# A change to a kernel

A Trainium2 kernel in raw Bass. Each change is traced through the code before it is run; then its result is given, and at the end why.

## The inputs

From the reference program:

~~~python
kernel_name = 'mk_adj_ffn_d1_adj_r2_be3e5a'
~~~

The reference program's inputs, by name, type and shape:

~~~text
x: float32 [3327, 256]
adj: float32 [3327, 3327]
L0_gnn_Wks: float32 [8, 256, 64]
L0_gnn_Wqs: float32 [8, 256, 64]
L0_gnn_Wvs: float32 [8, 256, 64]
L0_gnn_Wo: float32 [8, 64, 256]
L0_ffn_gw1: float32 [256, 128]
L0_ffn_gb1: float32 [128]
L0_ffn_gw2: float32 [128, 8]
L0_ffn_gb2: float32 [8]
L0_ffn_we1: float32 [8, 256, 512]
L0_ffn_be1: float32 [8, 512]
L0_ffn_we2: float32 [8, 512, 256]
L0_ffn_be2: float32 [8, 256]
~~~

## The kernel

This version passes the check below. Parts that the changes do not touch are left out, as marked.

~~~python
from contextlib import ExitStack
import concourse.bass as bass
from concourse import mybir
F32 = mybir.dt.float32
F16 = mybir.dt.float16
BF16 = mybir.dt.bfloat16
I32 = mybir.dt.int32
ALU = mybir.AluOpType
ACT = mybir.ActivationFunctionType
AX = mybir.AxisListType.X
P = 128
NODES = 3327
TILES = -(-NODES // P)
CHUNKS = TILES // 2
N = TILES * P
C = 2 * P
D = 256
KT = D // P
H, DK = 8, 64
PAIRS = H // 2
EPS = 1e-5
MASKED = 1e16
VW = 2 * DK + 1
E, HID = 8, 512
MT = HID // P
TOP = 2
BLOCKS = TOP * TILES + E
DEPTH = 4
assert BLOCKS % DEPTH == 0
TABLE = {"upper": P, "rows": P, "blocks": BLOCKS, "multiples": TILES, "uses": TOP * TILES, "row": 1, "spare": 1}
TABLES = sum(TABLE.values())
AT = H * DK // P
HI, LO = 0, 1
LOADS = ((0, 5), (5, 10), (10, CHUNKS))
GROUPS = [4, 3, 3, 3, 3, 3, 3, 4]
FIRST = [sum(GROUPS[:g]) for g in range(len(GROUPS))]
NG = len(GROUPS)
assert sum(GROUPS) == TILES and NG % 2 == 0
MAXCOLS = 512
MAXBLOCKS = -(-N // MAXCOLS)
PIECE = 2 * N // H
WITH_GROUP = {6: (2, range(0, 1)), 7: (2, range(1, 3)), 8: (2, range(3, 5)), 1: (1, range(5, 7)),
              2: (1, range(7, 9)), 3: (1, range(9, 11)), 4: (1, range(11, 13)), 5: (1, range(13, 14))}
assert 2 * MAXBLOCKS == 14
POOL_GROUPS = (3,)
DVE_GROUPS = tuple(g for g in range(NG) if g not in POOL_GROUPS)
RING = 2 * MAXBLOCKS + 2
assert RING % 2 == 0
def by_twos(eng, body):
    with eng.Fori(0, CHUNKS // 2) as two:
        for i in range(2):
            body(two * 2 + i, i)
class Normalise:
    def __init__(self, sems, turned_in, src, stats, xT, half, small, rows_stored=None):
        self.s, self.turned_in, self.src, self.stats, self.xT = sems, turned_in, src, stats, xT
        self.xn, self.rows = half
# ... lines 57 to 59 left out
    def moments_of(self, v, loaded):
        s, work, std, stats = self.s, self.work, self.std, self.stats
        for (first, end), sem in loaded:
# ... lines 63 to 68 left out
        v.tensor_tensor(work[:, 1, :], m0, m1, ALU.add).then_inc(s["chain"], 1)
        v.tensor_tensor(work[:, 2, :], m0, m1, ALU.subtract).then_inc(s["chain"], 1)
        v.tensor_tensor(work[:, 3, :], q0, q1, ALU.add).then_inc(s["chain"], 1)
        v.wait_ge(s["chain"], 3)
        v.tensor_scalar(self.moments[:, :], work[:, 1, :], 0.5, None, ALU.mult).then_inc(s["chain"], 1)
        v.tensor_tensor(work[:, 4, :], work[:, 2, :], work[:, 2, :], ALU.mult).then_inc(s["chain"], 1)
        v.tensor_scalar(work[:, 0, :], work[:, 3, :], 1.0 / D, EPS, ALU.mult, ALU.add).then_inc(s["chain"], 1)
        v.wait_ge(s["chain"], 6)
        v.tensor_scalar(work[:, 1, :], work[:, 4, :], 0.25, None, ALU.mult).then_inc(s["chain"], 1)
        v.wait_ge(s["chain"], 7)
        v.tensor_tensor(work[:, 0, :], work[:, 0, :], work[:, 1, :], ALU.add).then_inc(s["moments"], 1)
# ... lines 80 to 94 left out
    def centre(self, v, c, i):
        v.wait_ge(self.s["xl"], c + 1)
        for u in range(2):
            v.tensor_scalar(self.xn[:, i, u, :], self.src[:, c * 2 + u, :], self.moments[:, bass.ds(c * 2 + u, 1)],
                            self.rstd[:, bass.ds(c * 2 + u, 1)], ALU.subtract, ALU.mult).then_inc(self.s["xn"], 1)
    def high(self, a, c, i):
        a.wait_ge(self.s["xn"], c * 2 + 2)
        a.wait_ge(self.turned_in[i], (c - i) * 8 + 16)
        if self.rows_stored:
            a.wait_ge(self.rows_stored[i], (c - i) * 8 + 16)
        a.activation(self.xh[:, i], self.xn[:, i], ACT.Copy).then_inc(self.s["xh"], 1)
    def low(self, v, c, i):
        v.wait_ge(self.s["xh"], c + 1)
        v.tensor_tensor(self.xl[:, i], self.xn[:, i], self.xh[:, i], ALU.subtract).then_inc(self.s["xl"], 1)
    def turn(self, sp, c, i):
        sp.wait_ge(self.s["xl"], c + 3)
# ... lines 111 to 115 left out
    def wait_turned(self, pe, c, i):
        pe.wait_ge(self.turned_in[i], (c - i) * 8 + 32)
def over_ahead(eng, prepare, use):
    for c in range(2):
        prepare(c, c)
# ... lines 121 to 127 left out
def project(nc, x, adj, w_qk, w_v, eye, q_dram, K, K2, V, spare):
    with ExitStack() as ctx:
        def sb(name, shape, dt):
            return ctx.enter_context(nc.sbuf_tensor(name, shape, dt))
        def ps(name, shape, dt):
            return ctx.enter_context(nc.psum_tensor(name, shape, dt))
        def sem(name):
            return ctx.enter_context(nc.semaphore(name))
# ... lines 136 to 159 left out
        stored = [[sem(f"{what}_stored{half}") for what in ("q_hi", "q_lo", "k_hi", "k_lo")] for half in range(2)]
# ... lines 161 to 163 left out
        def _(sp):
            for (first, end), loaded in zip(LOADS, x_loaded):
                tiles = slice(2 * first, 2 * end)
                sp.dma_start(x_all[:, tiles, :], x.rearrange("(t p) d -> p t d", p=P)[:, tiles, :]).then_inc(loaded, 16)
            sp.dma_start(wqk32, w_qk).then_inc(w_loaded, 16)
            sp.dma_start(wv32, w_v).then_inc(w_loaded, 16)
            for half in range(2):
                for done in stored[half]:
                    sp.sem_inc(done, 16)
            def store_chunk(c):
                for half in range(2):
                    pairs, heads = slice(half * 2, half * 2 + 2), slice(half * 4, half * 4 + 4)
                    sp.wait_ge(qk_free, c * PAIRS + half * 2 + 4)
                    for part in (HI, LO):
                        sp.dma_start(q_dram[part, pairs, :, c, :].rearrange("a d n -> d a n"),
                                     qk[0:DK, part, pairs, :]).then_inc(stored[half][part], 16)
                        sp.dma_start(K[part * DK:(part + 1) * DK, heads, bass.ds(c * C, C)],
                                     qk[DK:P, part, pairs, :].rearrange("d p (a n) -> d (p a) n", a=2)).then_inc(stored[half][2 + part], 16)
            normal.begin(sp)
            over_ahead(sp, lambda c, i: normal.turn(sp, c, i), lambda c, i: store_chunk(c))
            sp.wait_ge(norm["xn"], TILES)
            for c in range(H):
                sp.dma_start(spare[:, c * PIECE:(c + 1) * PIECE], adj[c]).then_inc(adj_in, 16)
            for half in range(2):
                for done in stored[half]:
                    sp.wait_ge(done, 16 * (1 + CHUNKS))
            sp.wait_ge(adj_in, 16 * H)
        @block.gpsimd
        def _(g):
            g.memset(K2[:, :, :], 0.0).then_inc(consts, 1)
            g.wait_ge(consts, 1)
            g.memset(K2[DK:DK + 1, :, :], 1.0).then_inc(consts, 1)
            g.wait_ge(consts, 2)
            g.memset(V[:, :, :, DK:DK + 1], 1.0).then_inc(consts, 1)
            g.wait_ge(consts, 3)
            g.wait_ge(w_hi, 1)
            g.tensor_tensor(wqk[:, LO], wqk32, wqk[:, HI], ALU.subtract).then_inc(w_lo, 1)
            g.tensor_tensor(wv[:, LO], wv32, wv[:, HI], ALU.subtract).then_inc(w_lo, 1)
        @block.vector
        def _(v):
            v.wait_ge(w_loaded, 32)
            v.tensor_scalar(wqk32[:, :, :, 0:DK], wqk32[:, :, :, 0:DK], DK ** -0.5, None, ALU.mult).then_inc(split_in, 1)
            normal.moments_of(v, list(zip(LOADS, x_loaded)))
            v.sem_inc(qk_free, 2)
            v.sem_inc(v_free, 2)
            def normalise(c, i):
                normal.centre(v, c, i)
                normal.low(v, c, i)
            def low_halves(c, i):
                for pair in range(PAIRS):
                    v.wait_ge(qk_hi, c * PAIRS + pair + 1)
                    v.tensor_tensor(qk[:, LO, pair, :], qk_ps[:, pair % 2, :], qk[:, HI, pair, :],
                                    ALU.subtract).then_inc(qk_free, 1)
                for u in range(2):
                    v.wait_ge(v_hi, c * 2 + u + 1)
                    v.tensor_tensor(V[:, c * 2 + u, :, DK + 1:VW],
                                    v_ps[:, u, :].rearrange("p (h d) -> p h d", h=H),
                                    V[:, c * 2 + u, :, 0:DK], ALU.subtract).then_inc(v_free, 1)
            over_ahead(v, normalise, low_halves)
        @block.scalar
        def _(a):
            a.wait_ge(split_in, 1)
            a.activation(wqk[:, HI], wqk32, ACT.Copy)
            a.activation(wv[:, HI], wv32, ACT.Copy).then_inc(w_hi, 1)
            normal.deviation(a)
            def high_halves(c, i):
                for pair in range(PAIRS):
                    a.wait_ge(qk_done, c * PAIRS + pair + 1)
                    for done in stored[pair // 2]:
                        a.wait_ge(done, 16 * (c + 1))
                    a.activation(qk[:, HI, pair, :], qk_ps[:, pair % 2, :], ACT.Copy).then_inc(qk_hi, 1)
                for u in range(2):
                    a.wait_ge(v_done, c * 2 + u + 1)
                    a.activation(V[:, c * 2 + u, :, 0:DK],
                                 v_ps[:, u, :].rearrange("p (h d) -> p h d", h=H), ACT.Copy).then_inc(v_hi, 1)
            over_ahead(a, lambda c, i: normal.high(a, c, i), high_halves)
        @block.tensor
        def _(pe):
            pe.wait_ge(w_lo, 2)
            def project_chunk(c, i):
                normal.wait_turned(pe, c, i)
                for pair in range(PAIRS):
                    pe.wait_ge(qk_free, c * PAIRS + pair + 1)
                    for i in range(2):
                        for n, (wp, xp, k) in enumerate((wp, xp, k) for k in range(KT)
                                                        for wp, xp in ((HI, HI), (HI, LO), (LO, HI))):
                            last = pe.matmul(qk_ps[:, pair % 2, i * C:(i + 1) * C], wqk[:, wp, k, 2 * pair + i, :],
                                             xT[:, bass.ds(c * 2, 2), xp, k, :],
                                             start=(n == 0), stop=(n == 3 * KT - 1))
                    last.then_inc(qk_done, 1)
                for u in range(2):
                    pe.wait_ge(v_free, c * 2 + u + 1)
                    for n, (wp, xp, k) in enumerate((wp, xp, k) for k in range(KT)
                                                    for wp, xp in ((HI, HI), (LO, HI), (HI, LO))):
                        last = pe.matmul(v_ps[:, u, :], xT[:, c * 2 + u, xp, k, :],
                                         wv[:, wp, k, :], start=(n == 0), stop=(n == 3 * KT - 1))
                    last.then_inc(v_done, 1)
            by_twos(pe, project_chunk)
            project_chunk(CHUNKS - 1, 0)
def attend(nc, adj, adj_t, eye, q_dram, K, K2, V, spare, att_dram):
    with ExitStack() as ctx:
        def sb(name, shape, dt):
            return ctx.enter_context(nc.sbuf_tensor(name, shape, dt))
        def ps(name, shape, dt):
            return ctx.enter_context(nc.psum_tensor(name, shape, dt))
        def sem(name):
            return ctx.enter_context(nc.semaphore(name))
        masks = [sb("mask0", [P, 2, 2 * N], BF16)[:, :, :],
                 spare[:, :].bitcast(BF16).rearrange("p (a n) -> p a n", a=2)]
        Q = sb("Q", [P, 2, H, C], F16)
        Q2 = sb("Q2", [P, 2, C], F16)
        prob = sb("prob", [P, 2, 4 * C], F32)
        prob_hl = sb("prob_hl", [P, 2, 2, 4 * C], F16)
        stage = sb("stage", [P, 2, PIECE], F32)
        out_sb = sb("out_sb", [P, 2, 2, VW], F32)
        att = sb("att", [P, 2, 2 * DK], F32)
        inv = sb("inv", [P, 2, 2], F32)
# ... lines 281 to 283 left out
        ident = sb("ident16", [P, P], F16)
        identb = sb("identb", [P, P], BF16)
        diag = sb("diag", [P, P], BF16)
        lift = sb("lift", [P, 1], F32)
        scores = ps("scores", [P, 2, 4 * C], F32)
        ring = ps("ring", [P, 2, MAXCOLS], F32)
        outp = ps("outp", [P, 2, 2, C], F32)
        eye_in, q_in, q2_in, k2_in = sem("eye_in"), sem("q_in"), [sem("q2_in0"), sem("q2_in1")], [sem("k2_in0"), sem("k2_in1")]
        const_v, const_a, const_p = sem("const_v"), sem("const_a"), sem("const_p")
        stage_in, piece_done = sem("stage_in"), sem("piece_done")
        turned_in = [sem(f"turned_in{i}") for i in range(H // 2)]
        diag_done = sem("diag_done")
        ring_full, ring_free = sem("ring_full"), sem("ring_free")
        rowmax_done, neg_done, row_done = sem("rowmax_done"), sem("neg_done"), sem("row_done")
        scores_done, probs_done, used = sem("scores_done"), sem("probs_done"), sem("used")
        lo_done, pool_lo_done = sem("lo_done"), sem("pool_lo_done")
        out_copied, inv_done, att_done, att_sum, stored = (sem("out_copied"), sem("inv_done"), sem("att_done"),
                                                           sem("att_sum"), sem("stored"))
        block = ctx.enter_context(nc.Block())
        def over_pairs(eng, pair_of_steps):
            def chunk(c, parity, last):
                with eng.Fori(0, PAIRS - 1) as pair:
                    pair_of_steps(c * H + pair * 2, c, pair, parity, parity, last)
                pair_of_steps(c * H + 2 * (PAIRS - 1), c, PAIRS - 1, parity, None if last else 1 - parity, last)
            with eng.Fori(0, CHUNKS // 2) as two:
                chunk(two * 2, 0, False)
                chunk(two * 2 + 1, 1, False)
            chunk(CHUNKS - 1, 0, True)
        def wait_low_half(eng, s, g):
            groups, done = (POOL_GROUPS, pool_lo_done) if g in POOL_GROUPS else (DVE_GROUPS, lo_done)
            eng.wait_ge(done, s * len(groups) + groups.index(g) + 3)
        @block.sync
        def _(sp):
            sp.dma_start(prob[:, 0, 0:P], eye).then_inc(eye_in, 16)
            def load_stage(s):
                sp.dma_start(stage[:, 0, :], adj[s]).then_inc(stage_in, 16)
                sp.dma_start(stage[:, 1, :], adj_t[s]).then_inc(stage_in, 16)
            def load_q(c, parity):
                for half in range(2):
                    sp.dma_start(Q[half * DK:(half + 1) * DK, parity].rearrange("d (a b) n -> d a (b n)", b=2),
                                 q_dram[HI, :, :, c, :].rearrange("a d n -> d a n")).then_inc(q_in, 16)
            def load_q2(u, pair, c):
                sp.dma_start(Q2[0:DK, u, :], q_dram[LO, pair, :, c, u * C:(u + 1) * C]).then_inc(q2_in[u], 16)
            def load_k2(u, pair):
                sp.dma_start(K2[0:DK, u, :], K[0:DK, pair * 2 + u, :]).then_inc(k2_in[u], 16)
            load_q(0, 0)
            sp.wait_ge(const_v, 1)
            load_k2(0, 0)
            load_q2(0, 0, 0)
            for i in range(H // 2):
                sp.wait_ge(piece_done, 2 * (i + 1))
                sp.dma_start(spare[:, 2 * i * PIECE:2 * (i + 1) * PIECE].rearrange("p (k n) -> p k n", k=2),
                             adj_t[2 * i:2 * i + 2].rearrange("k p n -> p k n")).then_inc(turned_in[i], 16)
            load_stage(H)
            def pair_of_steps(step, c, pair, parity, nxt, last):
                for u in range(2):
                    s = step + u
                    final = last and nxt is None and u == 1
                    if not final:
                        sp.wait_ge(scores_done, s * NG + 1)
                        if u == 0:
                            load_k2(1, pair)
                            load_q2(1, pair, c)
                        elif nxt is None or nxt != parity:
                            load_k2(0, 0)
                            load_q2(0, 0, c + 1)
                        else:
                            load_k2(0, pair + 1)
                            load_q2(0, pair + 1, c)
                    if not last:
                        sp.wait_ge(piece_done, (s + H + 1) * 2)
                        load_stage(s + H + 1)
                    if isinstance(pair, int) and u == 0 and not last:
                        load_q(c + 1, 1 - parity)
                sp.wait_ge(att_done, step + 4)
                sp.dma_start(att_dram[c, :, :, bass.ds(pair * 2 * DK, 2 * DK)], att[:, :, :]).then_inc(stored, 16)
            sp.sem_inc(stored, 16)
            over_pairs(sp, pair_of_steps)
            sp.wait_ge(stored, 16 + 16 * CHUNKS * PAIRS)
            sp.wait_ge(stage_in, 32 * ((CHUNKS - 1) * H + 1))
        @block.gpsimd
        def _(g):
            g.memset(neg[:, :, :], 0.0).then_inc(const_p, 1)
            g.memset(lift[:, :], -MASKED).then_inc(const_p, 1)
            def low_half(s, group):
                cols, i = GROUPS[group] * C, group % 2
                g.wait_ge(probs_done, s * NG + group + 3)
                g.tensor_tensor(prob_hl[:, i, LO, 0:cols], prob[:, i, 0:cols], prob_hl[:, i, HI, 0:cols],
                                ALU.subtract).then_inc(pool_lo_done, 1)
            def pair_of_steps(step, c, pair, parity, nxt, last):
                for u in range(2):
                    s = step + u
                    for group in POOL_GROUPS:
                        low_half(s, group)
                    o = out_sb[:, u]
                    g.wait_ge(out_copied, s + 3)
                    g.wait_ge(stored, (s - u) * 8 + 16)
                    g.tensor_tensor(o[:, :, 0:DK], o[:, :, 0:DK], o[:, :, DK + 1:VW], ALU.add).then_inc(att_sum, 1)
                    g.wait_ge(att_sum, s + 1)
                    g.wait_ge(inv_done, s + 1)
                    g.tensor_tensor(att[:, :, u * DK:(u + 1) * DK], o[:, :, 0:DK],
                                    inv[:, u, :].unsqueeze(2).to_broadcast([P, 2, DK]), ALU.mult).then_inc(att_done, 1)
            g.sem_inc(att_done, 2)
            g.sem_inc(pool_lo_done, 2)
            over_pairs(g, pair_of_steps)
        @block.vector
        def _(v):
            v.memset(Q2[:, :, :], 0.0).then_inc(const_v, 1)
            v.wait_ge(eye_in, 16)
            v.tensor_scalar(diag[:, :], prob[:, 0, 0:P], -1.0, 1e38, ALU.add, ALU.mult).then_inc(const_v, 1)
            v.sem_inc(lo_done, 2)
            def block_max(n, parity, b):
                tile, kb = divmod(b, MAXBLOCKS)
                cols = min(MAXCOLS, N - kb * MAXCOLS)
                v.wait_ge(ring_full, n * RING + b + 1)
                v.nop(nofuse=True)
                r = ring[:, b % 2, 0:cols]
                v.tensor_tensor_reduce(r, r, masks[parity][:, 0, bass.ds(tile * N + kb * MAXCOLS, cols)], 1.0, -3e38,
                                       ALU.add, ALU.max, blockmax[:, tile, kb:kb + 1]).then_inc(ring_free, 1)
            def row_max(n):
                v.wait_ge(ring_free, (n + 1) * 2 * MAXBLOCKS)
                v.tensor_reduce(rowmax[:, :], blockmax[:, :, :], AX, ALU.max).then_inc(rowmax_done, 1)
                v.wait_ge(rowmax_done, n + 1)
                v.tensor_scalar(neg[:, :, DK:DK + 1], rowmax[:, :].unsqueeze(2), -1.0, None, ALU.mult).then_inc(neg_done, 1)
            def low_half(s, g):
                n = s * NG + g
                cols = GROUPS[g] * C
                v.wait_ge(probs_done, n + 3)
                v.tensor_tensor(prob_hl[:, g % 2, LO, 0:cols], prob[:, g % 2, 0:cols], prob_hl[:, g % 2, HI, 0:cols],
                                ALU.subtract).then_inc(lo_done, 1)
            def invert(s, u):
                v.wait_ge(out_copied, s + 3)
                v.reciprocal(inv[:, u, :], out_sb[:, u, :, DK]).then_inc(inv_done, 1)
            def raise_diagonal(m):
                v.tensor_tensor(m, m, diag[:, :], ALU.max).then_inc(diag_done, 1)
            def mend(c, parity, block, pieces=(H, 2 * H - 1, 2 * H)):
                if block == 0:
                    v.wait_ge(piece_done, c * 2 * H + pieces[0])
                    raise_diagonal(masks[parity][:, 0, bass.ds(c * 2 * P, P)])
                    v.wait_ge(diag_done, c * 4 + 1)
                elif block == MAXBLOCKS:
                    v.wait_ge(piece_done, c * 2 * H + pieces[1])
                    raise_diagonal(masks[parity][:, 0, bass.ds(N + (c * 2 + 1) * P, P)])
                    v.wait_ge(diag_done, c * 4 + 2)
                elif block == 2 * MAXBLOCKS - 1:
                    v.wait_ge(piece_done, c * 2 * H + pieces[2])
                    for tile in range(2):
                        raise_diagonal(masks[parity][:, 1, bass.ds((c * 2 + tile) * C + tile * P, P)])
            v.wait_ge(const_v, 2)
            v.wait_ge(const_p, 1)
            for b in range(2 * MAXBLOCKS):
                mend(0, 0, b, (H // 2, H, H + H // 2))
                block_max(0, 0, b)
            row_max(0)
            for g in (6, 7, 8):
                for b in WITH_GROUP[g][1]:
                    block_max(1, 0, b)
            low_half(0, 0)
            def pair_of_steps(step, c, pair, parity, nxt, last):
                for u in range(2):
                    s = step + u
                    more = u == 0 or nxt is not None
                    for g in range(1, NG + 1):
                        ahead, blocks = WITH_GROUP.get(g, (0, ()))
                        there = nxt is not None or ahead + u < 2
                        beyond = there and ahead + u >= 2 and nxt != parity
                        for b in blocks if there else ():
                            if beyond and (ahead + u) % 2 == 0:
                                mend(c + 1, nxt, b)
                            block_max(s + ahead, nxt if beyond else parity, b)
                        if g == 5 and more:
                            row_max(s + 1)
                        if g in DVE_GROUPS:
                            low_half(s, g)
                        elif g == NG and more:
                            low_half(s + 1, 0)
                    invert(s, u)
            over_pairs(v, pair_of_steps)
        @block.scalar
        def _(a):
            a.wait_ge(eye_in, 16)
            a.activation(ident[:, :], prob[:, 0, 0:P], ACT.Copy)
            a.activation(identb[:, :], prob[:, 0, 0:P], ACT.Copy).then_inc(const_a, 1)
            a.wait_ge(const_p, 2)
            def mask_piece(n, k, parity, turned):
                a.wait_ge(stage_in, 32 * (n + 1 - H))
                a.activation(masks[parity][:, turned, bass.ds(k * PIECE, PIECE)], stage[:, turned, :],
                             ACT.Identity, bias=lift[:, 0:1], scale=MASKED).then_inc(piece_done, 1)
            def row_copy(n, u):
                for tile in range(2):
                    a.wait_ge(ring_full, n * RING + 2 * MAXBLOCKS + tile + 1)
                    a.activation(Q2[DK:P, u, tile * P:(tile + 1) * P], ring[DK:P, tile, 0:P],
                                 ACT.Copy).then_inc(row_done, 1)
            def exponents(s, g):
                n = s * NG + g
                cols = GROUPS[g] * C
                a.wait_ge(scores_done, n + 2)
                wait_low_half(a, *((s, g - 2) if g > 1 else (s - 1, g - 2 + NG)))
                a.activation(prob[:, g % 2, 0:cols], scores[:, g % 2, 0:cols], ACT.Exp)
                a.wait_ge(used, n + 1)
                a.activation(prob_hl[:, g % 2, HI, 0:cols], scores[:, g % 2, 0:cols], ACT.Exp).then_inc(probs_done, 1)
            def copy_out(s, u):
                a.wait_ge(used, s * NG + NG + 2)
                a.wait_ge(att_done, s + 1)
                a.activation(out_sb[:, u, :, :], outp[:, u, :, 0:VW], ACT.Copy).then_inc(out_copied, 1)
            for turned in range(2):
                for i in range(H // 2):
                    if turned:
                        a.wait_ge(turned_in[i], 16)
                    at = slice(2 * i * PIECE, 2 * (i + 1) * PIECE)
                    a.activation(masks[0][:, turned, at], spare[:, at], ACT.Identity, bias=lift[:, 0:1],
                                 scale=MASKED).then_inc(piece_done, 2)
            a.wait_ge(piece_done, 2 * H)
            a.sem_inc(row_done, 2)
            a.sem_inc(probs_done, 2)
            a.sem_inc(out_copied, 2)
            a.wait_ge(const_v, 1)
            row_copy(0, 0)
            exponents(0, 0)
            def pair_of_steps(step, c, pair, parity, nxt, last):
                for u in range(2):
                    s = step + u
                    more = u == 0 or nxt is not None
                    for g in range(1, NG):
                        if g == 6 and more:
                            row_copy(s + 1, 1 - u)
                        exponents(s, g)
                        if g in (1, 3) and not last:
                            mask_piece(s + H, pair * 2 + u, 1 - parity, g // 2)
                    if more:
                        exponents(s + 1, 0)
                    copy_out(s, u)
            over_pairs(a, pair_of_steps)
        @block.tensor
        def _(pe):
            def max_block(n, h, parity, b):
                tile, kb = divmod(b, MAXBLOCKS)
                cols = min(MAXCOLS, N - kb * MAXCOLS)
                if b < 2:
                    pe.wait_ge(row_done, n * 2 + b + 1)
                else:
                    pe.wait_ge(ring_free, n * 2 * MAXBLOCKS + b - 1)
                pe.matmul(ring[:, b % 2, 0:cols], Q[:, parity, h, tile * P:(tile + 1) * P],
                          K[:, h, kb * MAXCOLS:kb * MAXCOLS + cols], start=True, stop=True).then_inc(ring_full, 1)
            def row_turn(n):
                pe.wait_ge(neg_done, n + 1)
                for tile in range(2):
                    pe.wait_ge(ring_free, (n + 1) * 2 * MAXBLOCKS + tile - 1)
                    pe.matmul(ring[:, tile, 0:P], neg[:, tile, :], ident[:, :],
                              start=True, stop=True).then_inc(ring_full, 1)
            def score(s, u, h, parity, g, i):
                n, t = s * NG + g, FIRST[g] + i
                if i == 0:
                    pe.wait_ge(probs_done, n + 1)
                if i == 0 and g == 0:
                    pe.wait_ge(row_done, s * 2 + 4)
                    pe.wait_ge(q2_in[u], 8 * (s - u) + 16)
                    pe.wait_ge(k2_in[u], 8 * (s - u) + 16)
                o = scores[:, g % 2, i * C:(i + 1) * C]
                pe.matmul(o, K[:, h, t * P:(t + 1) * P], Q[:, parity, h, :], start=True, stop=False)
                pe.matmul(o, K2[:, u, t * P:(t + 1) * P], Q2[:, u, :], start=False, stop=False)
                last = pe.matmul(o, identb[:, :], masks[parity][:, 1, t * C:(t + 1) * C], start=False, stop=True)
                if i == GROUPS[g] - 1:
                    last.then_inc(scores_done, 1)
            def weigh(s, u, h, g, i):
                n, t = s * NG + g, FIRST[g] + i
                if i == 0:
                    wait_low_half(pe, s, g)
                if i == 0 and g == 0:
                    pe.wait_ge(out_copied, s + 1)
                for tile in range(2):
                    at = slice(i * C + tile * P, i * C + (tile + 1) * P)
                    pe.matmul(outp[:, u, tile, 0:VW], prob_hl[:, g % 2, HI, at], V[:, t, h, :],
                              start=(t == 0 and tile == 0), stop=False, skip_group_check=True)
                    last = pe.matmul(outp[:, u, tile, 0:DK + 1], prob_hl[:, g % 2, LO, at], V[:, t, h, 0:DK + 1],
                                     start=False, stop=(t == TILES - 1), skip_group_check=True)
                if i == GROUPS[g] - 1:
                    last.then_inc(used, 1)
            pe.sem_inc(scores_done, 1)
            pe.sem_inc(used, 2)
            pe.wait_ge(const_a, 1)
            pe.wait_ge(q_in, 32)
            for b in range(2 * MAXBLOCKS):
                max_block(0, 0, 0, b)
            row_turn(0)
            for g in (6, 7, 8):
                for b in WITH_GROUP[g][1]:
                    max_block(1, 1, 0, b)
                for i in range(GROUPS[g - 7]) if g > 6 else ():
                    score(0, 0, 0, 0, g - 7, i)
            def pair_of_steps(step, c, pair, parity, nxt, last):
                def the_step(ahead):
                    if ahead < 2:
                        return step + ahead, ahead, pair * 2 + ahead, parity
                    if nxt is None:
                        return None
                    return step + ahead, ahead % 2, (ahead - 2 if nxt != parity else pair * 2 + ahead), nxt
                for u in range(2):
                    s, _, h, _ = the_step(u)
                    for g in range(1, NG + 1):
                        ahead, blocks = WITH_GROUP.get(g, (0, ()))
                        other = the_step(u + ahead)
                        if g == 6 and the_step(u + 1):
                            row_turn(s + 1)
                        def max_blocks():
                            for b in blocks if other else ():
                                if b == 0 and ahead + u == 2 and nxt != parity:
                                    pe.wait_ge(q_in, 32 * (c + 2))
                                max_block(other[0], other[2], other[3], b)
                        if g != 6:
                            max_blocks()
                        scored = the_step(u + (g + 1) // NG)
                        for i in range(GROUPS[(g + 1) % NG]) if scored else ():
                            score(scored[0], scored[1], scored[2], scored[3], (g + 1) % NG, i)
                        if g == 6:
                            max_blocks()
                        for i in range(GROUPS[g - 1]):
                            weigh(s, u, h, g - 1, i)
            pe.wait_ge(piece_done, 2 * H)
            over_pairs(pe, pair_of_steps)
def mix(nc, x, att_dram, xn_dram, y_dram, table_values, w_o, gw1, gb1, gw2, gb2, we1, be1, we2, be2, eye, before, out):
    with ExitStack() as ctx:
        def sb(name, shape, dt):
            return ctx.enter_context(nc.sbuf_tensor(name, shape, dt))
        def ps(name, shape, dt):
            return ctx.enter_context(nc.psum_tensor(name, shape, dt))
        def sem(name):
            return ctx.enter_context(nc.semaphore(name))
# ... lines 612 to 631 left out
        att = sb("att_in", [P, 2, AT * P], F32)
# ... lines 633 to 700 left out
        stage_in, att_in = [sem("stage_in0"), sem("stage_in1")], [sem("att_in0"), sem("att_in1")]
# ... lines 702 to 714 left out
        turned, turned_copied, biased_done, summed = sem("turned"), sem("turned_copied"), sem("biased_done"), sem("summed")
        both, stored = sem("both"), sem("out_stored")
# ... lines 717 to 724 left out
        def load_experts(engine, n, count):
            return [engine.value_load(experts_i[0:1, bass.ds(n + k, 1)], min_val=0, max_val=E - 1) for k in range(count)]
# ... lines 727 to 737 left out
        def _(sp):
            sp.dma_start(small32[:, 0:AT * D].rearrange("p (k n) -> p k n", k=AT), w_o).then_inc(small_in, 16)
            sp.dma_start(small32[:, AT * D:AT * D + KT * P].rearrange("p (k n) -> p k n", k=KT), gw1).then_inc(small_in, 16)
            sp.dma_start(small32[:, AT * D + KT * P:], gw2).then_inc(small_in, 16)
            sp.dma_start(eye32[:, :], eye).then_inc(small_in, 16)
            for u in range(2):
                sp.dma_start(att[:, u, :], att_dram[0, :, u, :]).then_inc(att_in[u], 16)
            sp.dma_start(x1[:, :, :], x.rearrange("(t p) d -> p t d", p=P)).then_inc(x_in, 16)
            sp.dma_start(tables[:, :], table_values).then_inc(tables_in, 16)
            sp.dma_start(gb1_sb[:, :], gb1).then_inc(const_in, 16)
            sp.dma_start(gb2_sb[:, :], gb2.to_broadcast([P, E])).then_inc(const_in, 16)
            sp.dma_start(be1_sb[:, :, :], be1).then_inc(const_in, 16)
            sp.dma_start(be2_sb[:, :, :].rearrange("p e d -> p (e d)"), be2.to_broadcast([P, E * D])).then_inc(const_in, 16)
            sp.dma_start(before_sb[:, :, :].rearrange("p e d -> p (e d)"), before.to_broadcast([P, E * E])).then_inc(const_in, 16)
            with sp.Fori(1, CHUNKS) as c:
                for u in range(2):
                    sp.wait_ge(att_lo, c * 2 + u - 1)
                    sp.dma_start(att[:, u, :], att_dram[c, :, u, :]).then_inc(att_in[u], 16)
            sp.wait_ge(zeroed, 1)
            sp.dma_start(xn_dram[N:N + P].rearrange("p (a n) -> p a n", a=2),
                         zeros[:, :].unsqueeze(1).to_broadcast([P, 2, D])).then_inc(spare_set, 16)
            for i in range(2):
                sp.sem_inc(rows_stored[i], 16)
            normal.begin(sp)
            def store_rows(c, i):
                normal.turn(sp, c, i)
                sp.dma_start(xn_dram[bass.ds(c * C, C)].rearrange("(u p) n -> p u n", p=P),
                             rows[:, i].rearrange("p u a d -> p u (a d)")).then_inc(rows_stored[i], 16)
            by_twos(sp, store_rows)
            store_rows(CHUNKS - 1, 0)
            sp.wait_ge(rows_stored[0], 16 * (2 + CHUNKS // 2))
            sp.wait_ge(rows_stored[1], 16 * (1 + CHUNKS // 2))
            sp.wait_ge(spare_set, 16)
            sp.wait_ge(all_stored, 1)
            def load_y(c, i):
                sp.wait_ge(summed, c + 1)
                for k in range(TOP):
                    sp.dma_start(y_back[:, i, k], y_dram[bass.ds(c * C + k * N, C)].rearrange("(u p) d -> p u d", p=P)).then_inc(y_in[i], 16)
            def store_sum(c, i):
                sp.wait_ge(summed, c + 3)
                sp.dma_start(out[bass.ds(c * C, C)].rearrange("(u p) d -> p u d", p=P),
                             x1[:, bass.ds(c * 2, 2), :]).then_inc(stored, 16)
            def last_pass(c, i):
                load_y(c + 1, 1 - i)
                store_sum(c, i)
            load_y(0, 0)
            by_twos(sp, last_pass)
            store_sum(CHUNKS - 1, 0)
            sp.wait_ge(stored, 16 * CHUNKS)
# ... lines 787 to 818 left out
            def take(n, u):
                g.tensor_copy(source[u][:, :], source_i[:, bass.ds(n, 1)]).then_inc(index_set, 1)
# ... lines 821 to 854 left out
        def _(v):
# ... lines 856 to 889 left out
            def over_experts(row):
                return row.unsqueeze(2).to_broadcast([P, TILES, E])
# ... lines 892 to 949 left out
            USES = TOP * TILES
# ... lines 951 to 976 left out
            def low_half(n, u):
                v.wait_ge(hid_hi, n + 1)
                v.tensor_tensor(hid_hl[:, u, LO, :], hid[:, u, :], hid_hl[:, u, HI, :], ALU.subtract).then_inc(hid_lo, 1)
            def weigh(n, u, e):
                i = u % 2
                v.wait_ge(y_done, n + 3)
                v.tensor_tensor(biased[:, i, :], y_ps[:, i, 0:D], be2_sb[:, e, :], ALU.add).then_inc(biased_done, 1)
                v.wait_ge(biased_done, n + 3)
                if not isinstance(n, int) or n >= DEPTH:
                    v.wait_ge(y_stored[u], (n - u) * (16 // DEPTH))
                v.tensor_scalar(y[u], biased[:, i, :], block_weight[:, bass.ds(n, 1)], None, ALU.mult).then_inc(y_ready, 1)
# ... lines 988 to 1065 left out
        def _(pe):
            TERMS = ((HI, HI), (LO, HI), (HI, LO))
# ... lines 1068 to 1153 left out
                def there(ahead):
                    return not isinstance(n, int) or n + ahead < BLOCKS
# ... lines 1156 to 1167 left out
def gat_moe(nc, x, adj, adj_t, w_qk, w_v, w_o, gw1, gb1, gw2, gb2, we1, be1, we2, be2, eye, before, table_values, out):
    q_dram = nc.dram_tensor("q_dram", [2, PAIRS, DK, CHUNKS, 2 * C], F16, kind="Internal").ap()
    att_dram = nc.dram_tensor("att_dram", [CHUNKS, P, 2, H * DK], F32, kind="Internal").ap()
    with (nc.sbuf_tensor("K", [P, H, N], F16) as K, nc.sbuf_tensor("K2", [P, 2, N], F16) as K2,
          nc.sbuf_tensor("V", [P, TILES, H, VW], F16) as V, nc.sbuf_tensor("spare", [P, 2 * N], F32) as spare):
        project(nc, x, adj, w_qk, w_v, eye, q_dram, K, K2, V, spare)
        attend(nc, adj, adj_t, eye, q_dram, K, K2, V, spare, att_dram)
    xn_dram = nc.dram_tensor("xn_dram", [N + P, 2 * D], F16, kind="Internal").ap()
    y_dram = nc.dram_tensor("y_dram", [TOP * N + BLOCKS * P, D], F32, kind="Internal").ap()
    mix(nc, x, att_dram, xn_dram, y_dram, table_values, w_o, gw1, gb1, gw2, gb2, we1, be1, we2, be2, eye, before, out)
def kernel(**inputs):
# ... lines 1179 to 1211 left out
    for name, a in arrays.items():
        a = np.ascontiguousarray(a)
        feeds[f"in_{name}"] = a
        args.append(nc.dram_tensor(f"in_{name}", a.shape, mybir.dt.from_np(a.dtype), kind="ExternalInput").ap())
    out = nc.dram_tensor("out", (N, D), F32, kind="ExternalOutput").ap()
# ... lines 1217 to 1221 left out
~~~

## The check

Each version is built for the chip and then run in the instruction-level simulator with its race detector on. The run must end, and the outputs must be finite and agree with the reference within bounds. A version can fail by a data race, a semaphore race, a deadlock, NaN or inf, wrong values, a read of memory that it has not written, or a refusal by the build. The simulator fills memory that was never written with NaN and refuses most reads of bytes that still belong to an earlier tile. The race detector takes semaphore waits and drains, with what follows from them, as order. Queue order serves between TensorE's matmuls and transposes, except in the row-tile case below; on another engine it does not order a compute instruction's write after an earlier compute instruction's read, whatever the distance. It also counts as data races, when nothing orders them, two engines on one PSUM bank and 32-partition quadrant, reads included; two matmuls from different row tiles of one tiling mode into one bank and quadrant; and two Pool instructions in which different Q7 cores both read or both write the same 16 partitions, the cores being counted from each operand's start partition. A wait on an engine's compute instruction covers its earlier compute instructions. Most reads of SBUF or PSUM bytes last written under another tensor's name are refused, padding included.

## Change 1, to the kernel above

~~~diff
--- before.py
+++ after.py
@@ -32,18 +32,18 @@
 AT = H * DK // P
 HI, LO = 0, 1
 LOADS = ((0, 5), (5, 10), (10, CHUNKS))
-GROUPS = [4, 3, 3, 3, 3, 3, 3, 4]
+GROUPS = [3, 3, 3, 3, 3, 3, 3, 3, 2]
 FIRST = [sum(GROUPS[:g]) for g in range(len(GROUPS))]
 NG = len(GROUPS)
-assert sum(GROUPS) == TILES and NG % 2 == 0
+GCOLS = max(GROUPS) * C
+PROBS = 3
+assert sum(GROUPS) == TILES and NG % 2 == 1 and NG % PROBS == 0
 MAXCOLS = 512
 MAXBLOCKS = -(-N // MAXCOLS)
 PIECE = 2 * N // H
-WITH_GROUP = {6: (2, range(0, 1)), 7: (2, range(1, 3)), 8: (2, range(3, 5)), 1: (1, range(5, 7)),
-              2: (1, range(7, 9)), 3: (1, range(9, 11)), 4: (1, range(11, 13)), 5: (1, range(13, 14))}
+WITH_GROUP = {6: (2, range(0, 1)), 7: (2, range(1, 3)), 8: (2, range(3, 5)), 9: (2, range(5, 6)), 1: (1, range(6, 8)),
+              2: (1, range(8, 10)), 3: (1, range(10, 12)), 4: (1, range(12, 13)), 5: (1, range(13, 14))}
 assert 2 * MAXBLOCKS == 14
-POOL_GROUPS = (3,)
-DVE_GROUPS = tuple(g for g in range(NG) if g not in POOL_GROUPS)
 RING = 2 * MAXBLOCKS + 2
 assert RING % 2 == 0
 def by_twos(eng, body):
@@ -272,8 +272,8 @@
                  spare[:, :].bitcast(BF16).rearrange("p (a n) -> p a n", a=2)]
         Q = sb("Q", [P, 2, H, C], F16)
         Q2 = sb("Q2", [P, 2, C], F16)
-        prob = sb("prob", [P, 2, 4 * C], F32)
-        prob_hl = sb("prob_hl", [P, 2, 2, 4 * C], F16)
+        prob = sb("prob", [P, PROBS, GCOLS], F32)
+        prob_hl = sb("prob_hl", [P, PROBS, 2, GCOLS], F16)
         stage = sb("stage", [P, 2, PIECE], F32)
         out_sb = sb("out_sb", [P, 2, 2, VW], F32)
         att = sb("att", [P, 2, 2 * DK], F32)
@@ -284,7 +284,6 @@
         ident = sb("ident16", [P, P], F16)
         identb = sb("identb", [P, P], BF16)
         diag = sb("diag", [P, P], BF16)
-        lift = sb("lift", [P, 1], F32)
         scores = ps("scores", [P, 2, 4 * C], F32)
         ring = ps("ring", [P, 2, MAXCOLS], F32)
         outp = ps("outp", [P, 2, 2, C], F32)
@@ -296,7 +295,7 @@
         ring_full, ring_free = sem("ring_full"), sem("ring_free")
         rowmax_done, neg_done, row_done = sem("rowmax_done"), sem("neg_done"), sem("row_done")
         scores_done, probs_done, used = sem("scores_done"), sem("probs_done"), sem("used")
-        lo_done, pool_lo_done = sem("lo_done"), sem("pool_lo_done")
+        lo_done = sem("lo_done")
         out_copied, inv_done, att_done, att_sum, stored = (sem("out_copied"), sem("inv_done"), sem("att_done"),
                                                            sem("att_sum"), sem("stored"))
         block = ctx.enter_context(nc.Block())
@@ -309,9 +308,6 @@
                 chunk(two * 2, 0, False)
                 chunk(two * 2 + 1, 1, False)
             chunk(CHUNKS - 1, 0, True)
-        def wait_low_half(eng, s, g):
-            groups, done = (POOL_GROUPS, pool_lo_done) if g in POOL_GROUPS else (DVE_GROUPS, lo_done)
-            eng.wait_ge(done, s * len(groups) + groups.index(g) + 3)
         @block.sync
         def _(sp):
             sp.dma_start(prob[:, 0, 0:P], eye).then_inc(eye_in, 16)
@@ -364,34 +360,40 @@
         @block.gpsimd
         def _(g):
             g.memset(neg[:, :, :], 0.0).then_inc(const_p, 1)
-            g.memset(lift[:, :], -MASKED).then_inc(const_p, 1)
+            g.memset(out_sb[:, :, :, :], 1.0).then_inc(const_p, 1)
             def low_half(s, group):
-                cols, i = GROUPS[group] * C, group % 2
+                cols, i = GROUPS[group] * C, group % PROBS
                 g.wait_ge(probs_done, s * NG + group + 3)
                 g.tensor_tensor(prob_hl[:, i, LO, 0:cols], prob[:, i, 0:cols], prob_hl[:, i, HI, 0:cols],
-                                ALU.subtract).then_inc(pool_lo_done, 1)
+                                ALU.subtract).then_inc(lo_done, 1)
+            def finish(s, u, stores):
+                o = out_sb[:, u]
+                g.wait_ge(out_copied, s + 3)
+                if stores is not None:
+                    g.wait_ge(stored, stores)
+                g.tensor_tensor(o[:, :, 0:DK], o[:, :, 0:DK], o[:, :, DK + 1:VW], ALU.add).then_inc(att_sum, 1)
+                g.wait_ge(att_sum, s + 2)
+                g.wait_ge(inv_done, s + 2)
+                g.tensor_tensor(att[:, :, u * DK:(u + 1) * DK], o[:, :, 0:DK],
+                                inv[:, u, :].unsqueeze(2).to_broadcast([P, 2, DK]), ALU.mult).then_inc(att_done, 1)
             def pair_of_steps(step, c, pair, parity, nxt, last):
                 for u in range(2):
-                    s = step + u
-                    for group in POOL_GROUPS:
-                        low_half(s, group)
-                    o = out_sb[:, u]
-                    g.wait_ge(out_copied, s + 3)
-                    g.wait_ge(stored, (s - u) * 8 + 16)
-                    g.tensor_tensor(o[:, :, 0:DK], o[:, :, 0:DK], o[:, :, DK + 1:VW], ALU.add).then_inc(att_sum, 1)
-                    g.wait_ge(att_sum, s + 1)
-                    g.wait_ge(inv_done, s + 1)
-                    g.tensor_tensor(att[:, :, u * DK:(u + 1) * DK], o[:, :, 0:DK],
-                                    inv[:, u, :].unsqueeze(2).to_broadcast([P, 2, DK]), ALU.mult).then_inc(att_done, 1)
-            g.sem_inc(att_done, 2)
-            g.sem_inc(pool_lo_done, 2)
+                    for group in range(NG):
+                        low_half(step + u, group)
+                        if group == 2 and u == 0:
+                            finish(step - 1, 1, None)
+                        elif group == 2:
+                            finish(step, 0, step * 8 + 16)
+            g.wait_ge(const_p, 2)
+            g.sem_inc(att_done, 1)
+            g.sem_inc(lo_done, PROBS)
             over_pairs(g, pair_of_steps)
+            finish(CHUNKS * H - 1, 1, None)
         @block.vector
         def _(v):
             v.memset(Q2[:, :, :], 0.0).then_inc(const_v, 1)
             v.wait_ge(eye_in, 16)
             v.tensor_scalar(diag[:, :], prob[:, 0, 0:P], -1.0, 1e38, ALU.add, ALU.mult).then_inc(const_v, 1)
-            v.sem_inc(lo_done, 2)
             def block_max(n, parity, b):
                 tile, kb = divmod(b, MAXBLOCKS)
                 cols = min(MAXCOLS, N - kb * MAXCOLS)
@@ -405,15 +407,13 @@
                 v.tensor_reduce(rowmax[:, :], blockmax[:, :, :], AX, ALU.max).then_inc(rowmax_done, 1)
                 v.wait_ge(rowmax_done, n + 1)
                 v.tensor_scalar(neg[:, :, DK:DK + 1], rowmax[:, :].unsqueeze(2), -1.0, None, ALU.mult).then_inc(neg_done, 1)
-            def low_half(s, g):
-                n = s * NG + g
-                cols = GROUPS[g] * C
-                v.wait_ge(probs_done, n + 3)
-                v.tensor_tensor(prob_hl[:, g % 2, LO, 0:cols], prob[:, g % 2, 0:cols], prob_hl[:, g % 2, HI, 0:cols],
-                                ALU.subtract).then_inc(lo_done, 1)
             def invert(s, u):
                 v.wait_ge(out_copied, s + 3)
                 v.reciprocal(inv[:, u, :], out_sb[:, u, :, DK]).then_inc(inv_done, 1)
+            def mask_piece(n, k, parity, turned):
+                v.wait_ge(stage_in, 32 * (n + 1 - H))
+                v.tensor_scalar(masks[parity][:, turned, bass.ds(k * PIECE, PIECE)], stage[:, turned, :],
+                                MASKED, -MASKED, ALU.mult, ALU.add).then_inc(piece_done, 1)
             def raise_diagonal(m):
                 v.tensor_tensor(m, m, diag[:, :], ALU.max).then_inc(diag_done, 1)
             def mend(c, parity, block, pieces=(H, 2 * H - 1, 2 * H)):
@@ -430,15 +430,14 @@
                     for tile in range(2):
                         raise_diagonal(masks[parity][:, 1, bass.ds((c * 2 + tile) * C + tile * P, P)])
             v.wait_ge(const_v, 2)
-            v.wait_ge(const_p, 1)
+            v.wait_ge(const_p, 2)
             for b in range(2 * MAXBLOCKS):
                 mend(0, 0, b, (H // 2, H, H + H // 2))
                 block_max(0, 0, b)
             row_max(0)
-            for g in (6, 7, 8):
+            for g in (6, 7, 8, 9):
                 for b in WITH_GROUP[g][1]:
                     block_max(1, 0, b)
-            low_half(0, 0)
             def pair_of_steps(step, c, pair, parity, nxt, last):
                 for u in range(2):
                     s = step + u
@@ -453,37 +452,33 @@
                             block_max(s + ahead, nxt if beyond else parity, b)
                         if g == 5 and more:
                             row_max(s + 1)
-                        if g in DVE_GROUPS:
-                            low_half(s, g)
-                        elif g == NG and more:
-                            low_half(s + 1, 0)
-                    invert(s, u)
+                        if g in (1, 3) and not last:
+                            mask_piece(s + H, pair * 2 + u, 1 - parity, g // 2)
+                        if g == 3:
+                            invert(s - 1, 1 - u)
             over_pairs(v, pair_of_steps)
+            invert(CHUNKS * H - 1, 1)
         @block.scalar
         def _(a):
             a.wait_ge(eye_in, 16)
             a.activation(ident[:, :], prob[:, 0, 0:P], ACT.Copy)
             a.activation(identb[:, :], prob[:, 0, 0:P], ACT.Copy).then_inc(const_a, 1)
-            a.wait_ge(const_p, 2)
-            def mask_piece(n, k, parity, turned):
-                a.wait_ge(stage_in, 32 * (n + 1 - H))
-                a.activation(masks[parity][:, turned, bass.ds(k * PIECE, PIECE)], stage[:, turned, :],
-                             ACT.Identity, bias=lift[:, 0:1], scale=MASKED).then_inc(piece_done, 1)
             def row_copy(n, u):
                 for tile in range(2):
                     a.wait_ge(ring_full, n * RING + 2 * MAXBLOCKS + tile + 1)
                     a.activation(Q2[DK:P, u, tile * P:(tile + 1) * P], ring[DK:P, tile, 0:P],
                                  ACT.Copy).then_inc(row_done, 1)
-            def exponents(s, g):
+            def exponents(s, u, g):
                 n = s * NG + g
                 cols = GROUPS[g] * C
+                there = scores[:, (u + g) % 2, 0:cols]
                 a.wait_ge(scores_done, n + 2)
-                wait_low_half(a, *((s, g - 2) if g > 1 else (s - 1, g - 2 + NG)))
-                a.activation(prob[:, g % 2, 0:cols], scores[:, g % 2, 0:cols], ACT.Exp)
+                a.wait_ge(lo_done, n + 1)
+                a.activation(prob[:, g % PROBS, 0:cols], there, ACT.Exp)
                 a.wait_ge(used, n + 1)
-                a.activation(prob_hl[:, g % 2, HI, 0:cols], scores[:, g % 2, 0:cols], ACT.Exp).then_inc(probs_done, 1)
+                a.activation(prob_hl[:, g % PROBS, HI, 0:cols], there, ACT.Exp).then_inc(probs_done, 1)
             def copy_out(s, u):
-                a.wait_ge(used, s * NG + NG + 2)
+                a.wait_ge(used, s * NG + NG + PROBS)
                 a.wait_ge(att_done, s + 1)
                 a.activation(out_sb[:, u, :, :], outp[:, u, :, 0:VW], ACT.Copy).then_inc(out_copied, 1)
             for turned in range(2):
@@ -491,7 +486,7 @@
                     if turned:
                         a.wait_ge(turned_in[i], 16)
                     at = slice(2 * i * PIECE, 2 * (i + 1) * PIECE)
-                    a.activation(masks[0][:, turned, at], spare[:, at], ACT.Identity, bias=lift[:, 0:1],
+                    a.activation(masks[0][:, turned, at], spare[:, at], ACT.Copy, bias=-MASKED,
                                  scale=MASKED).then_inc(piece_done, 2)
             a.wait_ge(piece_done, 2 * H)
             a.sem_inc(row_done, 2)
@@ -499,19 +494,19 @@
             a.sem_inc(out_copied, 2)
             a.wait_ge(const_v, 1)
             row_copy(0, 0)
-            exponents(0, 0)
+            exponents(0, 0, 0)
+            exponents(0, 0, 1)
             def pair_of_steps(step, c, pair, parity, nxt, last):
                 for u in range(2):
                     s = step + u
                     more = u == 0 or nxt is not None
-                    for g in range(1, NG):
-                        if g == 6 and more:
+                    for g in range(2, NG):
+                        if g == 7 and more:
                             row_copy(s + 1, 1 - u)
-                        exponents(s, g)
-                        if g in (1, 3) and not last:
-                            mask_piece(s + H, pair * 2 + u, 1 - parity, g // 2)
+                        exponents(s, u, g)
                     if more:
-                        exponents(s + 1, 0)
+                        exponents(s + 1, 1 - u, 0)
+                        exponents(s + 1, 1 - u, 1)
                     copy_out(s, u)
             over_pairs(a, pair_of_steps)
         @block.tensor
@@ -539,7 +534,7 @@
                     pe.wait_ge(row_done, s * 2 + 4)
                     pe.wait_ge(q2_in[u], 8 * (s - u) + 16)
                     pe.wait_ge(k2_in[u], 8 * (s - u) + 16)
-                o = scores[:, g % 2, i * C:(i + 1) * C]
+                o = scores[:, (u + g) % 2, i * C:(i + 1) * C]
                 pe.matmul(o, K[:, h, t * P:(t + 1) * P], Q[:, parity, h, :], start=True, stop=False)
                 pe.matmul(o, K2[:, u, t * P:(t + 1) * P], Q2[:, u, :], start=False, stop=False)
                 last = pe.matmul(o, identb[:, :], masks[parity][:, 1, t * C:(t + 1) * C], start=False, stop=True)
@@ -548,25 +543,25 @@
             def weigh(s, u, h, g, i):
                 n, t = s * NG + g, FIRST[g] + i
                 if i == 0:
-                    wait_low_half(pe, s, g)
+                    pe.wait_ge(lo_done, n + PROBS + 1)
                 if i == 0 and g == 0:
                     pe.wait_ge(out_copied, s + 1)
                 for tile in range(2):
                     at = slice(i * C + tile * P, i * C + (tile + 1) * P)
-                    pe.matmul(outp[:, u, tile, 0:VW], prob_hl[:, g % 2, HI, at], V[:, t, h, :],
+                    pe.matmul(outp[:, u, tile, 0:VW], prob_hl[:, g % PROBS, HI, at], V[:, t, h, :],
                               start=(t == 0 and tile == 0), stop=False, skip_group_check=True)
-                    last = pe.matmul(outp[:, u, tile, 0:DK + 1], prob_hl[:, g % 2, LO, at], V[:, t, h, 0:DK + 1],
+                    last = pe.matmul(outp[:, u, tile, 0:DK + 1], prob_hl[:, g % PROBS, LO, at], V[:, t, h, 0:DK + 1],
                                      start=False, stop=(t == TILES - 1), skip_group_check=True)
                 if i == GROUPS[g] - 1:
                     last.then_inc(used, 1)
             pe.sem_inc(scores_done, 1)
-            pe.sem_inc(used, 2)
+            pe.sem_inc(used, PROBS)
             pe.wait_ge(const_a, 1)
             pe.wait_ge(q_in, 32)
             for b in range(2 * MAXBLOCKS):
                 max_block(0, 0, 0, b)
             row_turn(0)
-            for g in (6, 7, 8):
+            for g in (6, 7, 8, 9):
                 for b in WITH_GROUP[g][1]:
                     max_block(1, 1, 0, b)
                 for i in range(GROUPS[g - 7]) if g > 6 else ():
@@ -592,9 +587,9 @@
                                 max_block(other[0], other[2], other[3], b)
                         if g != 6:
                             max_blocks()
-                        scored = the_step(u + (g + 1) // NG)
-                        for i in range(GROUPS[(g + 1) % NG]) if scored else ():
-                            score(scored[0], scored[1], scored[2], scored[3], (g + 1) % NG, i)
+                        scored = the_step(u + (g + 2) // NG)
+                        for i in range(GROUPS[(g + 2) % NG]) if scored else ():
+                            score(scored[0], scored[1], scored[2], scored[3], (g + 2) % NG, i)
                         if g == 6:
                             max_blocks()
                         for i in range(GROUPS[g - 1]):
~~~

### Trace

1. The diff, hunk by hunk.
 - Constants: GROUPS has nine entries (eight 3s and a 2), so NG=9; GCOLS=768 and PROBS=3 are new; WITH_GROUP is re-dealt; POOL_GROUPS and DVE_GROUPS go.
 - Buffers: `prob` and `prob_hl` get three slots, `lift` goes, and `pool_lo_done` merges into `lo_done`.
 - Pool: takes every low half, memsets `out_sb`, and runs `finish` one step late for u=1.
 - Vector: loses the low halves, gains `mask_piece`, and runs `invert` one step late at g==3.
 - Scalar: loses `mask_piece` and `lift`; `exponents` runs two groups ahead, with scores slot (u+g)%2; `row_copy` moves to g==7.
 - Tensor: scores run two groups ahead; `used` starts at 3.

2. Sizes. NODES=3327 gives TILES=26, N=3328, CHUNKS=13, MAXBLOCKS=7 and PIECE=832. The GROUPS sum is 26, NG is odd and 9%3=0, so the asserts hold. `prob` grows from 8192 to 9216 bytes per partition, and so does `prob_hl`. Growth of 2 KiB is small, and the total cannot be formed from the printed lines. PSUM is untouched at 4+2+2 banks.

3. Are the slots right? With n=9s+g and an even first step, n%2=(u+g)%2 and n%3=g%3.
 - `score` waits `probs_done` >= n+1. Starting from 2, that means exponents n-2 are done, the previous user of the scores slot.
 - `exponents` waits `lo_done` >= n+1 and `used` >= n+1. Both start at 3, so both mean user n-3 is done.
 - Pool's low half waits `probs_done` >= n+3, its own exponents.
 - `weigh` waits `lo_done` >= n+4, its own low half.
 - For n=0, 1, 2 the initial counts satisfy the reuse waits. The triple buffering closes.

4. Does the prologue stall? PE scores groups 0, 1, 2 for g=7, 8, 9. Group 2 needs `probs_done` >= 3, which `exponents(0, 0, 0)` gives before any loop. In the loop at g=1 PE scores group 3, so none is skipped. Scalar's `exponents(0,0,1)` needs only the group 1 score. No cycle here.

5. The late finish. `invert(-1, 1)` needs `out_copied` >= 2, given by the initial increment, and reads `out_sb` memset to 1.0; Vector waits `const_p` >= 2. `finish(-1,1,None)` waits `att_sum` 1 and `inv_done` 1, and raises `att_done` from 1 to 2. After finish(s), `att_done` is s+3. The store's wait for step+4 is therefore finish(step+1), and `copy_out`'s s+1 is finish(s-2). The store waits on work in the next pair's group 2, but the K2, Q2 and stage loads that work needs are issued before the store's wait, so no cycle closes there.

6. Could Vector's increments of `piece_done` mix with Scalar's first 16? Vector's first `mask_piece` follows `block_max(1, 0, 6)` and 7. Those need `ring_full` increments that PE issues only after `pe.wait_ge(piece_done, 2 * H)`. So Scalar's eight increments of 2 have all been met. The same chain orders Scalar's reads of `spare` before Vector writes `masks[1]` over it.

7. Mask reuse: does a piece overwrite what PE still reads? At step 8, g=1 and 3, Vector writes the mask of chunk 0. PE's last scores of chunk 0 are issued at g=6 of step 7, and Vector has passed later `ring_full` waits by then. Ordered.

8. Now the mask pieces against `mend`, both on Vector. Inside one g the order is: `for b in blocks`: `mend(c + 1, nxt, b)`, then `block_max`; afterwards `if g in (1, 3) and not last: mask_piece(...)`. Could a mend need a piece that comes later in Vector's own stream?
 - Block 0: g=6, u=0 of the last pair, step 6 of chunk 0. It needs 16+8=24. Pieces of steps 0 to 6 are in, 16+14=30. It passes.
 - Block 7 (`block == MAXBLOCKS`): the new table has `1: (1, range(6, 8))`, so block 7 falls in g=1. Take u=1, pair=3, step 7, parity 0, nxt=1. `ahead + u` is 2 and nxt != parity, so `beyond` is true and the even test is true. `mend(1, 1, 7)` runs `v.wait_ge(piece_done, c * 2 * H + pieces[1])`, which is 16+15=31.

9. Count `piece_done` at that point. Scalar's prologue adds 8 times 2, making 16. Vector adds two per step at g=1 and g=3, for steps 0 to 6, making 14. The total is 30. The 31st increment is `mask_piece(15, 7, 1, 0)` at step 7, g=1, which stands after the blocks of that same g.

10. Can anyone else supply the 31st? Scalar's `mask_piece` and its calls are removed, its prologue increments are used up, and no other engine increments `piece_done`. Vector waits on an instruction behind it on its own in-order queue. In the old table block 7 was in group 2 and the piece came from Scalar at its own g=1, so the wait could be met. Now it cannot, on any schedule.

11. Does `last` or `nxt` skip this case? The first chunk is `chunk(two * 2, 0, False)` with two=0. Its last call passes nxt=1-parity=1 and last=False, so the mend runs. Block 13 in g=5 would come after both pieces, but Vector never reaches it. PE then starves on `ring_free`, and the rest stop behind it.

12. Remaining places. `ACT.Copy, bias=-MASKED` is an immediate scale and bias, which the Trainium skill gives as ACTIVATE operands. `tensor_scalar` with two immediates is ordinary on Vector. `row_copy` at g==7 writes Q2 slot 1-u after `exponents(s,6)`, whose `scores_done` wait covers the slot's earlier readers. `inv[:, u]` is rewritten only after `copy_out`, which waited for the matching finish.

13. Weighing: buffers, initial counts and late finish agree, and no earlier race was found through steps 0 to 6. The certain fault is Vector's self-wait at step 7, g=1, for `piece_done` 31 with only 30 ahead of it. The forecast is a hang in the first chunk.

Verdict before the run: it deadlocks (chance of passing: 3 in 100).

### Result

The version deadlocked.

~~~text
DeadlockException: Deadlock detected!
simulate(): machine quiescent with 8 timeline(s) still parked — deadlock:
  Core 0: DVE waits for an instruction of its own.
  The program has branches, so an instruction said to be still to come may never run.
  Core 0: DVE is stuck at I-15319 (FusedRegOps, just before kernel.py:418): piece_done (Sem142) is 30 and must be >= 31. DVE I-2457 (TensorScalarPtr, kernel.py:415) adds 1 on each pass of its loop, and DVE is stuck in that loop at I-15319; 15 more instructions would add to it.
  Core 0: PL is stuck at I-1934 (TensorTensor, kernel.py:377): inv_done (Sem158) is 7 and must be >= 8. DVE I-2489 (Reciprocal, kernel.py:412) adds 1 on each pass of its loop, and DVE is stuck in that loop at I-15319; 12 more instructions would add to it.
  Core 0: ACT is stuck at I-3917 (EventSemaphore, just before kernel.py:477): scores_done (Sem153) is 68 and must be >= 69. PE I-4806 (Matmult, kernel.py:540) adds 1 on each pass of its loop, and PE is stuck in that loop at I-6464; 104 more instructions would add to it.
  Core 0: SP is stuck at I-15259 (FusedRegOps, just before kernel.py:315): piece_done (Sem142) is 30 and must be >= 32. DVE I-2457 (TensorScalarPtr, kernel.py:415) adds 1 on each pass of its loop, and DVE is stuck in that loop at I-15319; 15 more instructions would add to it.
  Core 0: PE is stuck at I-6464 (Matmult, kernel.py:521): ring_free (Sem149) is 119 and must be >= 120. DVE I-16235
~~~

## Trying a fix

Steps 8 to 10 found it: DVE's `piece_done` wait at 30 of 31 is `mend(1, 1, 7)`, whose supplier, `mask_piece` (TensorScalarPtr), follows in the same g. A repair must put block 7 after g=1, keeping block 6 ahead of the first piece for step 6's order.

~~~diff
--- before.py
+++ after.py
@@ -42,6 +42,6 @@
 MAXBLOCKS = -(-N // MAXCOLS)
 PIECE = 2 * N // H
-WITH_GROUP = {6: (2, range(0, 1)), 7: (2, range(1, 3)), 8: (2, range(3, 5)), 9: (2, range(5, 6)), 1: (1, range(6, 8)),
-              2: (1, range(8, 10)), 3: (1, range(10, 12)), 4: (1, range(12, 13)), 5: (1, range(13, 14))}
+WITH_GROUP = {6: (2, range(0, 1)), 7: (2, range(1, 3)), 8: (2, range(3, 5)), 9: (2, range(5, 6)), 1: (1, range(6, 7)),
+              2: (1, range(7, 9)), 3: (1, range(9, 11)), 4: (1, range(11, 13)), 5: (1, range(13, 14))}
 assert 2 * MAXBLOCKS == 14
 RING = 2 * MAXBLOCKS + 2
~~~

At step 7, `mask_piece` in g=1 raises `piece_done` to 31 before block 7 waits in g=2. Block 13 in g=5 still follows the 32nd. All 14 blocks stay in order on PE and Vector, and buffer sizes do not change. The remaining risk is a fault beyond the first chunk: Vector now rewrites masks it read itself, but `row_max` waits `ring_free` for those reads and `diag_done` covers the raised diagonals. A pass is likely. Chance of passing: 85 in 100.

The patched version passed the check.

The run confirms that the patch cures the self-wait; the patched version was not run on a chip. "must put block 7 after g=1" is too strong: moving `mask_piece` ahead of the blocks in g=1 would also meet this wait. Nor does step 6's order need block 6 first: PE's block 0 already waits `row_done`, raised after Scalar's `piece_done` wait for 16. Blocks 7, 9 and 11 move one group later; only 7 had to. The entries of `WITH_GROUP` for groups 2 to 5 are again those of the passing kernel; the rest of the change is kept.

## Why change 1 failed

The rule comes from the code, and the message confirms it: a wait cannot be met by an increment that stands later in the same engine's stream.

The passing kernel was protected twice: block 7 came in g=2, and Scalar supplied the piece. The change removed both, and the patch restores the first.

A chip would likely hang too (not run): the Trainium skill makes VectorE's queue strict FIFO, and no other engine supplies the increment.

The trace in hindsight. The forecast of a deadlock was right; steps 8 to 10 decided it.

Step 1 is incomplete in "one step late for u=1": `finish(step, 0, step * 8 + 16)` runs inside step+1, so both halves are late.

Step 3 is false in "For n=0, 1, 2 the initial counts satisfy the reuse waits": `score` at n=2 needs `probs_done` 3 against an initial 2, as step 4 itself says.

The patched version's pass settles, for the check, the doubts over slots, the late finish, mask reuse and the `ACT.Copy` immediates, all of which it keeps. Step 2 left the SBUF total open because lines are left out; both the failing and the patched version built.

To carry over. When work that raises a semaphore moves onto the engine that also waits on it, count, on each trip where a wait runs, the increments standing before it in that engine's own order and those that other engines can still supply; re-dealing loop work can move that wait ahead of its increment.
